# A change to a kernel

A Trainium2 kernel in Tile for eight cores. Each change is traced through the code before it is run; then its result is given, and at the end why.

## The inputs

From the reference program:

~~~python
kernel_name = 'mk_xattn_ffn_d1_seqx_r2_2a6144'
~~~

The reference program's inputs, by name, type and shape, before any split over the cores:

~~~text
x: bfloat16 [1, 4096, 512]
ctx_1024: bfloat16 [1, 3202, 512]
L0_xattn_Wk: bfloat16 [512, 512]
L0_xattn_Wv: bfloat16 [512, 512]
L0_xattn_bv: bfloat16 [512]
L0_xattn_Wq: bfloat16 [512, 512]
L0_xattn_bq: bfloat16 [512]
L0_xattn_Wo: bfloat16 [512, 512]
L0_xattn_bo: bfloat16 [512]
L0_ffn_w_router: bfloat16 [512, 16]
L0_ffn_w_fc: bfloat16 [16, 512, 256]
L0_ffn_w_gate: bfloat16 [16, 512, 256]
L0_ffn_w_proj: bfloat16 [16, 256, 512]
~~~

## The kernel

This version passes the check below.

~~~python
import contextlib
import numpy as np
import concourse.bass as bass
import concourse.tile as tile
from concourse import mybir
import ml_dtypes
from concourse.libnrt import PhysicalAddress, get_dma_mask_from_physical, logical_to_physical_core_id
from concourse.dve_ops import TENSOR_MUL_SAT, TENSOR_SCALAR_MUL_SAT
F32 = mybir.dt.float32
BF = mybir.dt.bfloat16
F16 = mybir.dt.float16
I32 = mybir.dt.int32
U32 = mybir.dt.uint32
AF = mybir.ActivationFunctionType
OP = mybir.AluOpType
GRP = [list(range(8))]
EPS = 1e-5
NK = 3202
BIG = 3.0e38
SCL = float(1.0 / np.sqrt(512.0))
def input_shard_spec():
    return {"x": (None, ("core_a", "core_b", "hbm"), None)}
def allgather(tc, every, mine, pattern):
    with tc.collective(replica_groups=GRP, shared_outs=[every], sems=1) as cc:
        (recv,) = cc.sems
        inc = cc.remote_dma_broadcast_einops(every, mine, remote_sem=recv, repeat=pattern)
        cc.wait_inc(recv, inc, acquire=[every])
def kernel(tc, ins, outs):
    nc = tc.nc
    PE_, ACT_, DVE_, POOL_, SP_ = (mybir.EngineType.PE, mybir.EngineType.Activation, mybir.EngineType.DVE, mybir.EngineType.Pool, mybir.EngineType.SP)
    AX = mybir.AxisListType.X
    g = lambda k: ins[k]
    x_d, ctx_d = g("x"), g("ctx_1024")
    Wk_d, Wq_d, Wv_d, Wo_d = [g("L0_xattn_" + n) for n in ("Wk", "Wq", "Wv", "Wo")]
    bq_d, bv_d, bo_d = [g("L0_xattn_" + n) for n in ("bq", "bv", "bo")]
    wr_d, wf_d, wg_d, wp_d = [g("L0_ffn_" + n) for n in ("w_router", "w_fc", "w_gate", "w_proj")]
    out_d = outs[0]
    idb_d = nc.inline_tensor(np.eye(128).astype(ml_dtypes.bfloat16), name="idb")
    ltri_d = nc.inline_tensor(np.triu(np.ones((128, 128)), 1).astype(ml_dtypes.bfloat16), name="ltri")
    pm_d = nc.inline_tensor(np.tril(np.ones((8, 8)), -1).astype(np.float32), name="pmask")
    pid = nc.sync.partition_id()
    own = nc.partition_id()
    es = contextlib.ExitStack()
    with es:
        pers = es.enter_context(tc.sbuf_pool(name="pers", bufs=1))
        kpool = es.enter_context(tc.sbuf_pool(name="kpool", bufs=1, side="right"))
        vstack = contextlib.ExitStack()
        vpool = vstack.enter_context(tc.sbuf_pool(name="vpool", bufs=1, side="right"))
        pst = contextlib.ExitStack()
        psum = pst.enter_context(tc.psum_pool(name="psum", bufs=1))
        def ps_mm():
            return psum.tile([128, 512], F32, name="mm", tag="mm", bufs=3)
        def ps_tp(shape, dt):
            return psum.tile(shape, dt, name="tp", tag="tp", bufs=2)
        def ps_acc():
            return psum.tile([128, 512], F32, name="acc", tag="acc", bufs=1)
        def ps_sm(shape):
            return psum.tile(shape, F32, name="sm", tag="sm", bufs=2)
        flip = [0]
        def act_copy(out, in_):
            nc.scalar.activation(out, in_, AF.Copy)
        def evac(out, in_):
            flip[0] ^= 1
            if flip[0]:
                nc.vector.tensor_copy(out, in_)
            else:
                act_copy(out, in_)
        def p_(shape, dt, name):
            return pers.tile(shape, dt, name=name)
        idb = p_([128, 128], BF, "idb_s")
        nc.sync.dma_start(out=idb[:], in_=idb_d[:, :])
        idh = p_([128, 128], F16, "idh_s")
        ltri = p_([128, 128], BF, "ltri_s")
        ones = p_([128, 128], BF, "ones_s")
        pmask = p_([128, 8], F32, "pmask_s")
        iota16 = p_([128, 16], F32, "iota16")
        qT = p_([128, 4, 512], F16, "qT")
        xb = p_([128, 4, 512], F32, "xb")
        wr = p_([128, 4, 16], BF, "wr")
        mhalf = p_([128, 1], F32, "mhalf")
        phalf = p_([128, 4], F32, "phalf")
        zero16 = p_([128, 16], F32, "zero16")
        iota = p_([128, 1024], F16, "iota")
        nc.vector.memset(mhalf[:], -0.5)
        nc.vector.memset(phalf[:], 0.5)
        nc.vector.memset(zero16[:], 0.0)
        csum = p_([128, 16], F32, "csum")
        xh = p_([128, 4, 512], F16, "xh")
        OH = p_([128, 4, 32], BF, "OH")
        p01 = p_([128, 4, 2], F32, "p01")
        aux = p_([128, 4, 2, 18], F16, "aux")
        cnt = p_([128, 32], F32, "cnt")
        rank = p_([128, 4, 32], F32, "rank")
        allc = p_([128, 8, 32], F32, "allc")
        K = kpool.tile([128, 8, 5, 402], F16, name="K", offset=0)
        V = vpool.tile([128, 8, 3, 512], F16, name="V")
        Vr = vpool.tile([128, 512], F16, name="Vr")
        Vl = vpool.tile([2, 8, 512], F16, name="Vl")
        with tc.sbuf_pool(name="st", bufs=1) as st:
            def s_(shape, dt, name):
                return st.tile(shape, dt, name=name)
            W = {n: s_([128, 4, 512], BF, "W" + n) for n in "kqvo"}
            def loadw(q, n, d):
                q.dma_start(out=W[n][:], in_=d[:, :].rearrange("(t p) d -> p t d", p=128))
            ctxs = s_([128, 3, 512], BF, "ctxs")
            ctxe = s_([18, 512], BF, "ctxe")
            loadw(nc.scalar, "k", Wk_d)
            nc.sync.dma_start(out=ctxs[:], in_=ctx_d[0, bass.ds(pid * 400, 384), :].rearrange("(t p) d -> p t d", p=128))
            nc.sync.dma_start(out=ctxe[:], in_=ctx_d[0, bass.ds(pid * 400 + 384, 18), :])
            bqv = s_([8, 128], BF, "bqv")
            nc.gpsimd.dma_start(out=bqv[0:4, :], in_=bq_d[:].rearrange("(t p) -> t p", p=128))
            nc.gpsimd.dma_start(out=bqv[4:8, :], in_=bv_d[:].rearrange("(t p) -> t p", p=128))
            loadw(nc.sync, "q", Wq_d)
            loadw(nc.sync, "v", Wv_d)
            loadw(nc.sync, "o", Wo_d)
            x_s = s_([128, 4, 512], BF, "x_s")
            nc.sync.dma_start(out=x_s[:], in_=x_d[0, :, :].rearrange("(t p) d -> p t d", p=128))
            bo_bc = s_([128, 512], BF, "bo_bc")
            nc.gpsimd.dma_start(out=bo_bc[:], in_=bo_d[:].rearrange("(o d) -> o d", o=1).broadcast_to([128, 512]))
            nc.sync.dma_start(out=pmask[:], in_=pm_d[bass.ds(pid, 1), :].broadcast_to([128, 8]))
            nc.sync.dma_start(out=ltri[:], in_=ltri_d[:, :])
            nc.sync.dma_start(out=wr[:], in_=wr_d[:, :].rearrange("(t p) e -> p t e", p=128))
            nc.vector.tensor_copy(idh[:], idb[:])
            nc.vector.memset(ones[:], 1.0)
            nc.gpsimd.iota(iota16[:], [[1, 16]], base=0, channel_multiplier=0, allow_small_or_imprecise_dtypes=True)
            nc.gpsimd.iota(iota[:], [[1, 1024]], base=0, channel_multiplier=0, allow_small_or_imprecise_dtypes=True)
            for k in range(2):
                nc.gpsimd.iota(aux[:, :, k, 16], [[128, 4]], base=0, channel_multiplier=1, allow_small_or_imprecise_dtypes=True)
            warm = ps_acc()
            def spin(n, w=128):
                for _ in range(n):
                    nc.tensor.matmul(warm[:, 0:w], ones[:], (ones if w == 128 else iota)[:, 0:w], start=True, stop=True)
            turn = [0]
            def st_tp(dt=BF):
                turn[0] += 1
                if turn[0] % 2:
                    return ps_tp([128, 512], dt)
                return psum.tile([128, 512], dt, name="mm", tag="mm", bufs=3)
            def tr4(dst, src, ev, dt=BF):
                for i in range(4):
                    tp = st_tp(dt)
                    for t in range(4):
                        nc.tensor.transpose(tp[:, t * 128 : (t + 1) * 128], src[:, t, i * 128 : (i + 1) * 128], (idb if dt == BF else idh)[:])
                    ev(dst[:, i, :], tp[:])
            vcopy = nc.vector.tensor_copy
            with tc.manual_schedule(engines={PE_, DVE_, ACT_}):
                spin(36)
                WkT = s_([128, 4, 512], BF, "WkT")
                tr4(WkT, W["k"], evac)
                ctxT = s_([128, 4, 402], BF, "ctxT")
                for dt in range(4):
                    tp = st_tp()
                    for t in range(3):
                        nc.tensor.transpose(tp[:, t * 128 : (t + 1) * 128], ctxs[:, t, dt * 128 : (dt + 1) * 128], idb[:])
                    nc.tensor.transpose(tp[:, 384:402], ctxe[:, dt * 128 : (dt + 1) * 128], idb[0:18, 0:18])
                    evac(ctxT[:, dt, :], tp[:, 0:402])
                bT = s_([128, 8], BF, "bT")
                brep = s_([128, 4, 128], BF, "brep")
                tp = ps_tp([128, 8], BF)
                nc.tensor.transpose(tp[:], bqv[:], idb[0:8, 0:8])
                vcopy(bT[:], tp[:])
                bTf = s_([128, 8], F32, "bTf")
                vcopy(bTf[:], tp[:])
                vcopy(brep[:], bT[:, 0:4].unsqueeze(2).broadcast_to([128, 4, 128]))
                K1T = s_([128, 4, 402], F16, "K1T")
                for et in range(4):
                    mm = ps_mm()
                    for dt in range(4):
                        nc.tensor.matmul(mm[:, 0:402], WkT[:, dt, et * 128 : (et + 1) * 128], ctxT[:, dt, :], start=dt == 0, stop=dt == 3)
                    vcopy(K1T[:, et, :], mm[:, 0:402])
                WvT = s_([128, 4, 512], BF, "WvT")
                tr4(WvT, W["v"], act_copy)
                mineK = s_([128, 5, 402], F16, "mineK")
                def k2(ct):
                    mm = ps_mm()
                    for et in range(4):
                        nc.tensor.matmul(mm[:, 0:402], W["q"][:, et, ct * 128 : (ct + 1) * 128], K1T[:, et, :], start=et == 0, stop=et == 3)
                    evac(mineK[:, ct, :], mm[:, 0:402])
                def bcast(cc, i, out, in_, pat):
                    inc = cc.remote_dma_broadcast_einops(out, in_, remote_sem=cc.sems[i], repeat=pat)
                    cc.wait_inc(cc.sems[i], inc, acquire=[out])
                with tc.collective(replica_groups=GRP, shared_outs=[K[:]], sems=2) as cc:
                    k2(0)
                    k2(1)
                    bcast(cc, 0, K[:, :, 0:2, :].rearrange("p r a k -> p r (a k)"), mineK[:, 0:2, :].rearrange("p a k -> p (a k)"), "R p f -> S p R f")
                    mm = ps_mm()
                    for i in range(4):
                        nc.tensor.matmul(mm[:, 0:402], brep[:, i, :], K1T[:, i, :], start=i == 0, stop=i == 3)
                    act_copy(mineK[:, 4, :], mm[:, 0:402])
                    k2(2)
                    k2(3)
                    bcast(cc, 1, K[:, :, 2:5, :].rearrange("p r a k -> p r (a k)"), mineK[:, 2:5, :].rearrange("p a k -> p (a k)"), "R p f -> S p R f")
                stt = s_([128, 4, 6], F32, "stt")
                mv = s_([128, 4, 2], F32, "mv")
                ve = s_([128, 4], F32, "ve")
                rstd = s_([128, 4], F32, "rstd")
                xn = s_([128, 4, 512], F16, "xn")
                for t in range(4):
                    nc.vector.bn_stats(stt[:, t, :], x_s[:, t, :])
                for t in range(4):
                    nc.vector.bn_aggr(mv[:, t, :], stt[:, t, :])
                nc.vector.tensor_scalar(ve[:], mv[:, :, 1], EPS, None, OP.add)
                nc.gpsimd.tensor_tensor(rstd[:], ve[:], mhalf[:].broadcast_to([128, 4]), OP.pow)
                for t in range(4):
                    nc.gpsimd.tensor_tensor(xb[:, t, :], x_s[:, t, :], bo_bc[:], OP.add)
                V1T = s_([128, 4, 402], F16, "V1T")
                for et in range(4):
                    mm = ps_mm()
                    for dt in range(4):
                        nc.tensor.matmul(mm[:, 0:402], WvT[:, dt, et * 128 : (et + 1) * 128], ctxT[:, dt, :], start=dt == 0, stop=dt == 3)
                    if et % 2:
                        nc.scalar.activation(V1T[:, et, :], mm[:, 0:402], AF.Identity, bias=bTf[:, 4 + et : 5 + et])
                    else:
                        nc.vector.tensor_scalar(V1T[:, et, :], mm[:, 0:402], bTf[:, 4 + et : 5 + et], None, OP.add)
                WoT = s_([128, 4, 512], BF, "WoT")
                tr4(WoT, W["o"], evac)
                for t in range(4):
                    nc.vector.tensor_scalar(xn[:, t, :], x_s[:, t, :], mv[:, t, 0:1], rstd[:, t : t + 1], OP.subtract, OP.mult)
                mineV = s_([128, 3, 512], F16, "mineV")
                mineE = s_([18, 512], F16, "mineE")
                for t in range(4):
                    m = (128, 128, 128, 18)[t]
                    lo = t * 128
                    mm = ps_mm()
                    for et in range(4):
                        nc.tensor.matmul(mm[0:m, :], V1T[:, et, lo : lo + m], WoT[:, et, :], start=et == 0, stop=et == 3)
                    evac(mineV[:, t, :] if t < 3 else mineE[:], mm[0:m, :])
                with tc.collective(replica_groups=GRP, shared_outs=[V[:], Vr[:], Vl[:]], sems=3) as cc:
                    bcast(cc, 0, V[:].rearrange("p r a k -> p r (a k)"), mineV[:].rearrange("p a k -> p (a k)"), "R p f -> S p R f")
                    bcast(cc, 1, Vr[:], mineE[0:16, :], "R p f -> S (R p) f")
                    bcast(cc, 2, Vl[:], mineE[16:18, :], "R p f -> S p R f")
                tr4(qT, xn, evac, F16)
                sm = ps_sm([128, 16])
                for ct in range(4):
                    nc.tensor.matmul(sm[:], ones[:], wr[:, ct, :], start=ct == 0, stop=ct == 3)
                vcopy(csum[:], sm[:])
        ews = es.enter_context(tc.sbuf_pool(name="ew", bufs=1))
        wf = ews.tile([128, 16, 4, 256], BF, name="wf")
        wg = ews.tile([128, 16, 4, 256], BF, name="wg")
        for e in range(0, 16, 4):
            nc.sync.dma_start(out=wg[:, e : e + 4, :, :], in_=wg_d[e : e + 4, :, :].rearrange("e (t p) h -> p e t h", p=128))
            nc.sync.dma_start(out=wf[:, e : e + 4, :, :], in_=wf_d[e : e + 4, :, :].rearrange("e (t p) h -> p e t h", p=128))
        at_stack = contextlib.ExitStack()
        at = at_stack.enter_context(tc.sbuf_pool(name="at", bufs=1, side="right"))
        def t_(shape, dt, name, bufs=1):
            return at.tile(shape, dt, name=name, tag=name, bufs=bufs)
        st_ = [dict() for _ in range(4)]
        def S_init(t):
            st_[t]["srow"] = t_([128, NK], F32, "srow", 2)
            st_[t]["mx"] = t_([128, 8], F32, "mx", 2)
        def S_chunk(t, R):
            srow, mx = st_[t]["srow"], st_[t]["mx"]
            w = 402 if R == 7 else 400
            mm = ps_mm()
            for ct in range(4):
                nc.tensor.matmul(mm[:, 0:w], qT[:, ct, t * 128 : (t + 1) * 128], K[:, R, ct, 0:w], start=ct == 0, stop=ct == 3)
            nc.vector.tensor_tensor_reduce(srow[:, R * 400 : R * 400 + w], mm[:, 0:w], K[:, R, 4, 0:w], 1.0, -3.0e38, OP.add, OP.max, mx[:, R : R + 1])
        def softmax(t):
            srow, mx = st_[t]["srow"], st_[t]["mx"]
            nb = t_([128, 1], F32, "nb", 2)
            m1 = t_([128, 1], F32, "m1", 2)
            nc.vector.reduce_max(m1[:], mx[:], axis=AX)
            nc.vector.tensor_scalar(nb[:], m1[:], -SCL, None, OP.mult)
            P = t_([128, NK], F16, "P", 2)
            l = t_([128, 1], F32, "l", 2)
            nc.scalar.activation(P[:], srow[:], AF.Exp, bias=nb[:], scale=SCL, accum_out=l[:])
            Prem = t_([128, 128], F16, "Prem", 2)
            nc.gpsimd.tensor_copy(Prem[:].rearrange("p (r k) -> p r k", k=16), P[:, 0:3200].rearrange("p (r k) -> p r k", k=400)[:, :, 384:400])
            bl = [(P[:, R * 400 + i * 128 : R * 400 + (i + 1) * 128], V[:, R, i, :], 128) for R in range(8) for i in range(3)]
            bl += [(Prem[:], Vr[:], 128), (P[:, 3200:3202], Vl[:, 7, :], 2)]
            st_[t].update(l=l, bl=bl, PT=[None] * 4)
        def T(t, b):
            bl = st_[t]["bl"][b * 8 : b * 8 + 8]
            tp = ps_tp([128, 8, 128], F16)
            PT = t_([128, 8, 128], F16, "PT", 4)
            for j, (pa, _, m) in enumerate(bl):
                nc.tensor.transpose(tp[0:m, j, :], pa, idh[:])
            if b == 3:
                nc.vector.tensor_copy(PT[:, 0, :], tp[:, 0, :])
                nc.vector.tensor_copy(PT[0:2, 1, :], tp[0:2, 1, :])
            else:
                nc.vector.tensor_copy(PT[:], tp[:])
            st_[t]["PT"][b] = PT
        def PV(t, b):
            if b == 0:
                st_[t]["acc"] = ps_acc()
            acc, PT = st_[t]["acc"], st_[t]["PT"][b]
            for j, (_, va, m) in enumerate(st_[t]["bl"][b * 8 : b * 8 + 8]):
                nc.tensor.matmul(acc[:], PT[0:m, j, :], va, start=b == 0 and j == 0, stop=b == 3 and j == 1)
        def post(t):
            x2 = xb[:, t, :]
            rl = t_([128, 1], F32, "rl", 2)
            nc.vector.reciprocal(rl[:], st_[t]["l"][:])
            nc.vector.scalar_tensor_tensor(x2, st_[t]["acc"][:], rl[:], x2, OP.mult, OP.add)
            xhi = t_([128, 512], F16, "xhi")
            act_copy(xhi[:], x2)
            s6 = t_([128, 6], F32, "s6", 2)
            mv2 = t_([128, 2], F32, "mv2", 2)
            r2 = t_([128, 1], F32, "r2", 2)
            nm = t_([128, 1], F32, "nm", 2)
            nmr = t_([128, 1], F32, "nmr", 2)
            nc.vector.bn_stats(s6[:], x2)
            nc.vector.bn_aggr(mv2[:], s6[:])
            v2e = t_([128, 1], F32, "v2e", 2)
            nc.vector.tensor_scalar(v2e[:], mv2[:, 1:2], EPS, None, OP.add)
            nc.gpsimd.tensor_tensor(r2[:], v2e[:], mhalf[:], OP.pow)
            nc.vector.tensor_scalar(nm[:], mv2[:, 0:1], -1.0, None, OP.mult)
            nc.gpsimd.tensor_tensor(nmr[:], nm[:], r2[:], OP.mult)
            nc.scalar.activation(xh[:, t, :], x2, AF.Identity, bias=nmr[:], scale=r2[:])
            st_[t].update(xhi=xhi, r2=r2, nm=nm)
        def RT_T(t):
            d = st_[t]
            tp = ps_tp([128, 4, 128], F16)
            for i in range(4):
                nc.tensor.transpose(tp[:, i, :], d["xhi"][:, i * 128 : (i + 1) * 128], idh[:])
            d["xhT"] = t_([128, 4, 128], F16, "xhT")
            nc.vector.tensor_copy(d["xhT"][:], tp[:])
        def RT_L(t):
            d = st_[t]
            lg = ps_sm([128, 16])
            for i in range(4):
                nc.tensor.matmul(lg[:], d["xhT"][:, i, :], wr[:, i, :], start=i == 0, stop=i == 3)
            lgs = t_([128, 16], F32, "lgs", 2)
            t8 = t_([128, 8], F32, "t8", 2)
            ix = t_([128, 8], U32, "ix", 2)
            ixf = t_([128, 2], F32, "ixf", 2)
            nmx = t_([128, 1], F32, "nmx", 2)
            e16 = t_([128, 16], F32, "e16", 2)
            z = t_([128, 1], F32, "z", 2)
            e2 = t_([128, 1], F32, "e2", 2)
            nc.vector.scalar_tensor_tensor(lgs[:], csum[:], d["nm"][:], lg[:], OP.mult, OP.add)
            nc.vector.max(t8[:], lgs[:])
            nc.vector.max_index(ix[:], t8[:], lgs[:])
            nc.vector.tensor_copy(ixf[:], ix[:, 0:2])
            nc.vector.tensor_tensor(OH[:, t, :].rearrange("p (k e) -> p k e", k=2), iota16[:].unsqueeze(1).broadcast_to([128, 2, 16]), ixf[:].unsqueeze(2).broadcast_to([128, 2, 16]), OP.is_equal)
            nc.vector.tensor_scalar(nmx[:], t8[:, 0:1], d["r2"][:], -1.0, OP.mult, OP.mult)
            nc.scalar.activation(e16[:], lgs[:], AF.Exp, bias=nmx[:], scale=d["r2"][:], accum_out=z[:])
            nc.scalar.activation(e2[:], t8[:, 1:2], AF.Exp, bias=nmx[:], scale=d["r2"][:])
            d.update(z=z, e2=e2)
        def RT_R(t):
            d = st_[t]
            rp = ps_sm([128, 32])
            for t2 in range(t):
                nc.tensor.matmul(rp[:], ones[:], OH[:, t2, :], start=t2 == 0, stop=False)
            nc.tensor.matmul(rp[:], ltri[:], OH[:, t, :], start=t == 0, stop=True)
            nc.vector.tensor_copy(rank[:, t, :], rp[:])
            nc.vector.reciprocal(p01[:, t, 0:1], d["z"][:])
            nc.vector.tensor_tensor(p01[:, t, 1:2], d["e2"][:], p01[:, t, 0:1], OP.mult)
        with tc.manual_schedule(engines={PE_, DVE_, ACT_}):
            S_init(0)
            for R in range(8):
                S_chunk(0, R)
            softmax(0)
            for t in range(3):
                S_init(t + 1)
                for R in range(8):
                    S_chunk(t + 1, R)
                    if t > 0 and R == 1:
                        RT_T(t - 1)
                    if t > 0 and R == 2:
                        RT_L(t - 1)
                    if t > 0 and R == 4:
                        RT_R(t - 1)
                    if R == 5:
                        T(t, 0)
                    if R == 6:
                        T(t, 1)
                softmax(t + 1)
                T(t, 2)
                PV(t, 0)
                T(t, 3)
                PV(t, 1)
                PV(t, 2)
                if t == 2:
                    T(3, 0)
                PV(t, 3)
                post(t)
            T(3, 1)
            PV(3, 0)
            T(3, 2)
            RT_T(2)
            PV(3, 1)
            T(3, 3)
            RT_L(2)
            PV(3, 2)
            RT_R(2)
            PV(3, 3)
            post(3)
            wp = kpool.tile([128, 16, 2, 512], BF, name="wp", offset=0)
            for e in range(0, 16, 4):
                nc.sync.dma_start(out=wp[:, e : e + 4, :, :], in_=wp_d[e : e + 4, :, :].rearrange("e (t p) h -> p e t h", p=128))
            tabl = t_([128, 1], F32, "tabl")
            warm = ps_mm()
            spin(7, 512)
            RT_T(3)
            spin(3, 512)
            RT_L(3)
            spin(5, 512)
            cps = ps_sm([128, 32])
            for t in range(4):
                nc.tensor.matmul(cps[:], ones[:], OH[:, t, :], start=t == 0, stop=t == 3)
            nc.vector.tensor_copy(cnt[:], cps[:])
            RT_R(3)
            nc.scalar.activation(tabl[:], mhalf[:], AF.Silu)
            spin(12, 512)
        allgather(tc, allc[:], cnt[:], "R p f -> S p R f")
        pst.close()
        at_stack.close()
        vstack.close()
        mo = es.enter_context(tc.sbuf_pool(name="mo", bufs=1, side="right"))
        al = es.enter_context(tc.sbuf_pool(name="al", bufs=1, side="right"))
        def m_(shape, dt, name, bufs=1):
            return mo.tile(shape, dt, name=name, tag=name, bufs=bufs)
        n_e = m_([128, 16], F32, "n_e")
        inc = m_([128, 16], F32, "inc")
        lbase = m_([128, 32], F32, "lbase")
        nc.vector.tensor_tensor(n_e[:], cnt[:, 0:16], cnt[:, 16:32], OP.add)
        nc.vector.tensor_tensor_scan(inc[:], n_e[:], zero16[:], 0.0, OP.add, OP.add)
        nc.vector.tensor_tensor(lbase[:, 0:16], inc[:], n_e[:], OP.subtract)
        nc.vector.tensor_tensor(lbase[:, 16:32], lbase[:, 0:16], cnt[:, 0:16], OP.add)
        def pick(base, name):
            a = m_([128, 4, 32], F32, name + "a")
            o = m_([128, 4, 2], F32, name)
            nc.vector.tensor_tensor(a[:], rank[:], base[:].unsqueeze(1).broadcast_to([128, 4, 32]), OP.add)
            nc.vector.tensor_tensor(a[:], a[:], OH[:], OP.mult)
            nc.vector.tensor_reduce(o[:].rearrange("p t k -> p (t k)"), a[:].rearrange("p t (k e) -> p (t k) e", k=2), axis=AX, op=OP.add)
            return o
        sl = pick(lbase, "sl")
        offi = m_([1, 16, 2], I32, "offi")
        nc.vector.tensor_copy(offi[:, :, 0], lbase[0:1, 0:16])
        nc.vector.tensor_scalar(offi[:, :, 1], n_e[0:1, :], 1.0, None, OP.max)
        S = al.tile([128, 8, 1024], F16, name="S", offset=0)
        Sd = al.tile([128, 4, 1024], F16, name="Sd", offset=16384)
        XgF = m_([128, 8192], BF, "Xg")
        Xg = XgF[:, 0:6144].rearrange("p (c n) -> p c n", c=4)
        PwT = m_([128, 8, 512], BF, "PwT")
        sel = m_([128, 8, 16], BF, "sel")
        with tc.psum_pool(name="psd", bufs=1) as psd:
            for t in range(4):
                for k in range(2):
                    nc.vector.tensor_scalar(S[:, t * 2 + k, :], iota[:], sl[:, t, k : k + 1], None, OP.is_equal)
                nc.vector.tensor_tensor(Sd[:, t, :], S[:, t * 2, :], S[:, t * 2 + 1, :], OP.add)
            dps = {}
            for ch in range(2):
                for ct in range(4):
                    dps[ch, ct] = psd.tile([128, 512], F32, name="dp", tag="dp", bufs=6)
            def disp(ch, ct, t):
                nc.tensor.matmul(dps[ch, ct][:], xh[:, t, ct * 128 : (ct + 1) * 128], Sd[:, t, ch * 512 : (ch + 1) * 512], start=t == 0, stop=t == 3)
            base = m_([128, 32], F32, "base")
            tmpc = m_([128, 8, 32], F32, "tmpc")
            tot0 = m_([128, 16], F32, "tot0")
            nc.vector.tensor_tensor(tmpc[:], allc[:], pmask[:].unsqueeze(2).broadcast_to([128, 8, 32]), OP.mult)
            nc.vector.tensor_reduce(base[:], tmpc[:].rearrange("p r e -> p e r"), axis=AX, op=OP.add)
            nc.vector.tensor_reduce(tot0[:], allc[:, :, 0:16].rearrange("p r e -> p e r"), axis=AX, op=OP.add)
            nc.vector.tensor_tensor(base[:, 16:32], base[:, 16:32], tot0[:], OP.add)
            gp = pick(base, "gp")
            pk = m_([128, 4, 2], F32, "pk")
            pd = m_([128, 4, 2], F32, "pd")
            i511 = m_([128, 4, 2], F32, "i511")
            OH4 = OH[:].rearrange("p t (k e) -> p t k e", k=2)
            nc.vector.tensor_scalar(i511[:], gp[:], 511.0, None, OP.is_equal)
            nc.vector.scalar_tensor_tensor(pk[:], gp[:], 512.0, p01[:], OP.is_lt, OP.mult)
            nc.vector.tensor_tensor(pd[:], p01[:], pk[:], OP.subtract)
            nc.vector.tensor_tensor(aux[:, :, :, 0:16], OH4, i511[:].unsqueeze(3).broadcast_to([128, 4, 2, 16]), OP.mult)
            nc.vector.tensor_copy(aux[:, :, :, 17], pk[:])
            axp = psd.tile([128, 8, 18], F32, name="axp", tag="sm", bufs=2)
            with tc.manual_schedule(engines={PE_}):
                for t in range(4):
                    for ct in range(4):
                        disp(0, ct, t)
                for ct in range(4):
                    act_copy(Xg[:, ct, 0:512], dps[0, ct][:])
                for ct in range(4):
                    for t in range(4):
                        disp(1, ct, t)
                    act_copy(Xg[:, ct, 512:1024], dps[1, ct][:])
                    if ct == 1:
                        for s in range(8):
                            for i in range(8):
                                nc.tensor.matmul(axp[:, s, :], S[:, i, s * 128 : (s + 1) * 128], aux[:, i // 2, i % 2, :], start=i == 0, stop=i == 7)
            axs = m_([128, 8, 2], F32, "axs")
            nc.vector.tensor_copy(axs[:], axp[:, :, 16:18])
            nc.vector.tensor_copy(sel[:], axp[:, :, 0:16])
            for s in range(8):
                nc.gpsimd.tensor_scalar(PwT[:, s, :], iota[:, 0:512], axs[:, s, 0:1], axs[:, s, 1:2], OP.is_equal, OP.mult)
            dt2 = m_([128, 4, 2, 16], F32, "dt2")
            D8 = m_([128, 4, 8, 16], BF, "D8")
            D8T = m_([128, 4, 128], BF, "D8T")
            nc.gpsimd.tensor_tensor(dt2[:], OH4, pd[:].unsqueeze(3).broadcast_to([128, 4, 2, 16]), OP.mult)
            nc.gpsimd.tensor_tensor(dt2[:, :, 0, :], dt2[:, :, 0, :], dt2[:, :, 1, :], OP.add)
            nc.gpsimd.tensor_copy(D8[:], dt2[:, :, 0, :].unsqueeze(2).broadcast_to([128, 4, 8, 16]))
            tpd = psd.tile([128, 4, 128], BF, name="tpd", tag="sm", bufs=2)
            for t in range(4):
                nc.tensor.transpose(tpd[:, t, :], D8[:, t, :, :].rearrange("p r e -> p (r e)"), idb[:])
            act_copy(D8T[:], tpd[:])
        oT = m_([128, 4, 1536], BF, "oT")
        hT = m_([128, 2, 2, 512], BF, "hT")
        hs = m_([128, 4, 512], BF, "hs")
        xp = es.enter_context(tc.sbuf_pool(name="xp", bufs=1, side="right"))
        Xe = al.tile([128, 4, 4, 512], BF, name="Xe", offset=0)
        with tc.psum_pool(name="psf", bufs=1) as psf:
            pgf = psf.tile([128, 4, 512], F32, name="pgf")
            pout = psf.tile([128, 4, 512], F32, name="pout")
            s_xa, s_xd, s_g, s_f, s_sg, s_h, s_p, s_o = [tc.alloc_semaphore(n) for n in ("s_xa", "s_xd", "s_g", "s_f", "s_sg", "s_h", "s_p", "s_o")]
            done = {(s_xa, 8): [XgF], (s_xd, 8): [XgF], (s_g, 16): [Xe, wg], (s_f, 16): [Xe, wf], (s_sg, 16): [], (s_h, 16): [pgf, hs],
                    (s_p, 16): [hT, wp, offi], (s_o, 16): [pout, oT, offi]}
            def regs(eng, e2):
                _, v = nc.values_load_multi_w_load_instructions(offi[0:1, e2 * 2 : e2 * 2 + 2, :].rearrange("p e v -> p (e v)"), engines=(eng,), min_val=0, max_val=1024, skip_runtime_bounds_check_because="prefix sums of at most 1024 pairs")
                return [(v[0], v[1]), (v[2], v[3])]
            with tc.tile_critical(name="ffn", done=done):
                pinfo = {}
                def ready(e):
                    if e % 2 == 0:
                        pinfo[e], pinfo[e + 1] = regs(PE_, e // 2)
                    n = pinfo[e][1]
                    sr = nc.tensor.shape_register(e % 8)
                    nc.tensor.move_shape([sr], [[(1, n), (1, 1), (1, 1), (1, 1)]])
                    pinfo[e] = sr
                def up(e, bank, w, sem):
                    sr = pinfo[e]
                    for ht in range(2):
                        for ct in range(4):
                            i = nc.tensor.matmul(pgf[:, bank + ht, :].shape_from_register(sr), w[:, e, ct, ht * 128 : (ht + 1) * 128], Xe[:, 1 + e % 3, ct, :].shape_from_register(sr), start=ct == 0, stop=ct == 3)
                    i.then_inc(sem, 1)
                def gate(e):
                    ready(e)
                    nc.tensor.wait_ge((s_xa, s_xd)[e % 2], e // 2 + 1)
                    if e > 0:
                        nc.tensor.wait_ge(s_sg, e)
                    up(e, 0, wg, s_g)
                def fc(e):
                    if e > 0:
                        nc.tensor.wait_ge(s_h, e)
                    up(e, 2, wf, s_f)
                def proj(e):
                    sr = pinfo[e]
                    nc.tensor.wait_ge(s_h, e + 1)
                    if e > 0:
                        nc.tensor.wait_ge(s_o, e)
                    for et in range(4):
                        for ht in range(2):
                            i = nc.tensor.matmul(pout[:, et, :].shape_from_register(sr), wp[:, e, ht, et * 128 : (et + 1) * 128], hT[:, e % 2, ht, :].shape_from_register(sr), start=ht == 0, stop=ht == 1)
                    i.then_inc(s_p, 1)
                gate(0)
                fc(0)
                gate(1)
                for e in range(1, 16):
                    fc(e)
                    proj(e - 1)
                    if e < 15:
                        gate(e + 1)
                proj(15)
                ac = nc.scalar
                ainfo = {}
                def aready(e):
                    if e % 2 == 0:
                        ainfo[e], ainfo[e + 1] = regs(ACT_, e // 2)
                    off, n = ainfo[e]
                    sr = [ac.shape_register(4 * (e % 8) + j) for j in range(3)]
                    sh = [[(1, n), (512, 2), (1, 1), (1, 1)]]
                    if e % 2 == 0:
                        sh += [[(1, n), (off, 2), (1536, 4), (1, 1)], [(1, n), (2048 * (1 + e % 3), 2), (512, 4), (1, 1)]]
                    ac.move_shape(sr[: len(sh)], sh)
                    ainfo[e] = sr
                def acopy(e):
                    aready(e)
                    aready(e + 1)
                    sr = ainfo[e]
                    if e > 0:
                        ac.wait_ge(s_xa, e // 2)
                    if e > 2:
                        ac.wait_ge(s_f, e - 2)
                    ac.activation(Xe[:].rearrange("p a c n -> p (a c n)").shape_from_register(sr[2]), XgF[:].shape_from_register(sr[1]), AF.Copy).then_inc(s_xa, 1)
                acopy(0)
                acopy(2)
                for e in range(16):
                    s1 = ainfo[e][0]
                    ac.wait_ge(s_g, e + 1)
                    ac.activation(hs[:, e % 2 * 2 : e % 2 * 2 + 2, :].shape_from_register(s1), pgf[:, 0:2, :].shape_from_register(s1), AF.Silu).then_inc(s_sg, 1)
                    if e % 2 == 1 and e + 3 < 16:
                        acopy(e + 3)
                en = nc.vector
                dinfo = {}
                def dready(e):
                    if e % 2 == 0:
                        dinfo[e], dinfo[e + 1] = regs(DVE_, e // 2)
                    off, n = dinfo[e]
                    sr = [en.shape_register(4 * (e % 8) + j) for j in range(3)]
                    en.move_shape(sr, [[(1, n), (1, 1), (1, 1), (1, 1)], [(1, n), (512, 4), (1, 1), (1, 1)], [(1, n), (1536, 4), (1, 1), (1, 1)]])
                    dinfo[e] = (off, sr)
                def dcopy(e):
                    off, sr = dinfo[e]
                    if e > 2:
                        en.wait_ge(s_f, e - 2)
                    en.custom_op(TENSOR_SCALAR_MUL_SAT, out=Xe[:, 1 + e % 3, :, :].shape_from_register(sr[1]), in0=Xg[:, :, bass.ds(off, 512)].shape_from_register(sr[2]), s0=1.0, s1=1.0, imm2=BIG).then_inc(s_xd, 1)
                def place(e):
                    off, sr = dinfo[e]
                    en.wait_ge(s_p, e + 1)
                    en.custom_op(TENSOR_SCALAR_MUL_SAT, out=oT[:, :, bass.ds(off, 512)].shape_from_register(sr[2]), in0=pout[:, :, :].shape_from_register(sr[1]), s0=1.0, s1=1.0, imm2=BIG).then_inc(s_o, 1)
                for e in range(4):
                    dready(e)
                dcopy(1)
                for e in range(16):
                    s1 = dinfo[e][1][0]
                    h2 = e % 2 * 2
                    en.wait_ge(s_sg, e + 1)
                    en.wait_ge(s_f, e + 1)
                    for ht in range(2):
                        i = en.custom_op(TENSOR_MUL_SAT, out=hT[:, e % 2, ht, :].shape_from_register(s1), in0=hs[:, h2 + ht, :].shape_from_register(s1), in1=pgf[:, 2 + ht, :].shape_from_register(s1), s0=BIG, s1=-BIG)
                    i.then_inc(s_h, 1)
                    if e > 0:
                        place(e - 1)
                    if e % 2 == 0 and e + 3 < 16:
                        dcopy(e + 3)
                    if e % 2 == 1 and e + 3 < 16:
                        dready(e + 3)
                        dready(e + 4)
                place(15)
        psum3 = es.enter_context(tc.psum_pool(name="psum3", bufs=1))
        eo = xp.tile([128, 8, 512], BF, name="eo", offset=0)
        yo = hs
        ally = al.tile([128, 4, 7, 512], BF, name="ally", offset=0)
        cy = [None] * 4
        def C(t):
            cy[t] = psum3.tile([128, 512], F32, name="cy", tag="cy", bufs=4)
            for s in range(8):
                nc.tensor.matmul(cy[t][:], PwT[:, s, t * 128 : (t + 1) * 128], eo[:, s, :], start=s == 0, stop=False)
        def D(t):
            nc.tensor.matmul(cy[t][:], D8T[:, t, :], Ra[:], start=False, stop=True)
            nc.vector.tensor_tensor(yo[:, t, :], cy[t][:], xb[:, t, :], OP.add)
        with tc.manual_schedule(engines={PE_}):
            rps = psum3.tile([16, 512], F32, name="rps", tag="rps", bufs=1)
            for s in range(8):
                tp = psum3.tile([128, 512], BF, name="tp3", tag="tp3", bufs=3)
                for et in range(4):
                    nc.tensor.transpose(tp[:, et * 128 : (et + 1) * 128], oT[:, et, s * 128 : (s + 1) * 128], idb[:])
                evac(eo[:, s, :], tp[:])
                if s > 0:
                    nc.tensor.matmul(rps[:], sel[:, s - 1, :], eo[:, s - 1, :], start=s == 1, stop=False)
            nc.tensor.matmul(rps[:], sel[:, 7, :], eo[:, 7, :], start=False, stop=True)
            Rm = m_([16, 512], BF, "Rm")
            act_copy(Rm[:], rps[:])
            Ra = m_([128, 512], BF, "Ra")
            allgather(tc, Ra[:], Rm[:], "R e f -> S (R e) f")
            C(0)
            C(1)
            D(0)
            C(2)
            D(1)
            C(3)
            D(2)
            D(3)
        with tc.collective(replica_groups=GRP, shared_outs=[ally[:]], sems=4) as cc:
            for arm in tc.SwitchCoreId([POOL_], n=128):
                rk = arm.logical % 8
                dst = logical_to_physical_core_id(arm.logical - rk, 0)
                to = PhysicalAddress.from_phys(dst, node_id=arm.pa.node_id)
                mask = get_dma_mask_from_physical(arm.pa.phys, dst)
                if rk == 0:
                    cc.wait_entry_barrier(synchronizes=[])
                else:
                    for t in range(4):
                        cc.remote_dma(ally[:, t, rk - 1, :], yo[:, t, :], remote_sem=cc.sems[t], pid=to.pnc, routing_id=to.rid, dma_engine_mask=mask)
            with tc.If(own == 0):
                view = out_d[0, :, :].rearrange("(r t p) f -> t p r f", t=4, p=128)
                for t in range(4):
                    nc.scalar.dma_start(out=out_d[0, t * 128 : (t + 1) * 128, :], in_=yo[:, t, :])
                    cc.wait_inc(cc.sems[t], 80, acquire=[ally[:, t, :, :]])
                    nc.sync.dma_start(out=view[t, :, 1:8, :], in_=ally[:, t, :, :])
~~~

## The check

Each version is built for the chip and then run in the instruction-level simulator with its race detector on. The run must end, and the outputs must be finite and agree with the reference within bounds. A version can fail by a data race, a semaphore race, a deadlock, NaN or inf, wrong values, a read of memory that it has not written, or a refusal by the build. The simulator fills memory that was never written with NaN and refuses most reads of bytes that still belong to an earlier tile. Tile gives a tile its slot at its first write; tiles of one tag take their slots in the order in which the code first writes them, while other ready work may be reordered; a deadlock over slots is found when the kernel is built. The race detector takes semaphore waits and drains, with what follows from them, as order. Queue order serves between TensorE's matmuls and transposes, except in the row-tile case below; on another engine it does not order a compute instruction's write after an earlier compute instruction's read, whatever the distance. It also counts as data races, when nothing orders them, two engines on one PSUM bank and 32-partition quadrant, reads included; two matmuls from different row tiles of one tiling mode into one bank and quadrant; and two Pool instructions in which different Q7 cores both read or both write the same 16 partitions, the cores being counted from each operand's start partition. A wait on an engine's compute instruction covers its earlier compute instructions. Most reads of SBUF or PSUM bytes last written under another tensor's name are refused, padding included.

## Change 1, to the kernel above

~~~diff
--- before.py
+++ after.py
@@ -482,7 +482,7 @@
             nc.vector.tensor_copy(axs[:], axp[:, :, 16:18])
             nc.vector.tensor_copy(sel[:], axp[:, :, 0:16])
             for s in range(8):
-                nc.gpsimd.tensor_scalar(PwT[:, s, :], iota[:, 0:512], axs[:, s, 0:1], axs[:, s, 1:2], OP.is_equal, OP.mult)
+                nc.vector.tensor_scalar(PwT[:, s, :], iota[:, 0:512], axs[:, s, 0:1], axs[:, s, 1:2], OP.is_equal, OP.mult)
             dt2 = m_([128, 4, 2, 16], F32, "dt2")
             D8 = m_([128, 4, 8, 16], BF, "D8")
             D8T = m_([128, 4, 128], BF, "D8T")
@@ -502,7 +502,7 @@
             pgf = psf.tile([128, 4, 512], F32, name="pgf")
             pout = psf.tile([128, 4, 512], F32, name="pout")
             s_xa, s_xd, s_g, s_f, s_sg, s_h, s_p, s_o = [tc.alloc_semaphore(n) for n in ("s_xa", "s_xd", "s_g", "s_f", "s_sg", "s_h", "s_p", "s_o")]
-            done = {(s_xa, 8): [XgF], (s_xd, 8): [XgF], (s_g, 16): [Xe, wg], (s_f, 16): [Xe, wf], (s_sg, 16): [], (s_h, 16): [pgf, hs],
+            done = {(s_xa, 8): [XgF], (s_xd, 8): [XgF], (s_g, 16): [Xe, wg], (s_f, 32): [Xe, wf], (s_sg, 16): [], (s_h, 32): [pgf, hs],
                     (s_p, 16): [hT, wp, offi], (s_o, 16): [pout, oT, offi]}
             def regs(eng, e2):
                 _, v = nc.values_load_multi_w_load_instructions(offi[0:1, e2 * 2 : e2 * 2 + 2, :].rearrange("p e v -> p (e v)"), engines=(eng,), min_val=0, max_val=1024, skip_runtime_bounds_check_because="prefix sums of at most 1024 pairs")
@@ -519,9 +519,12 @@
                 def up(e, bank, w, sem):
                     sr = pinfo[e]
                     for ht in range(2):
+                        if bank and e > 0:
+                            nc.tensor.wait_ge(s_h, 2 * e - 1 + ht)
                         for ct in range(4):
                             i = nc.tensor.matmul(pgf[:, bank + ht, :].shape_from_register(sr), w[:, e, ct, ht * 128 : (ht + 1) * 128], Xe[:, 1 + e % 3, ct, :].shape_from_register(sr), start=ct == 0, stop=ct == 3)
-                    i.then_inc(sem, 1)
+                        if bank or ht:
+                            i.then_inc(sem, 1)
                 def gate(e):
                     ready(e)
                     nc.tensor.wait_ge((s_xa, s_xd)[e % 2], e // 2 + 1)
@@ -529,12 +532,10 @@
                         nc.tensor.wait_ge(s_sg, e)
                     up(e, 0, wg, s_g)
                 def fc(e):
-                    if e > 0:
-                        nc.tensor.wait_ge(s_h, e)
                     up(e, 2, wf, s_f)
                 def proj(e):
                     sr = pinfo[e]
-                    nc.tensor.wait_ge(s_h, e + 1)
+                    nc.tensor.wait_ge(s_h, 2 * e + 2)
                     if e > 0:
                         nc.tensor.wait_ge(s_o, e)
                     for et in range(4):
@@ -549,7 +550,11 @@
                     proj(e - 1)
                     if e < 15:
                         gate(e + 1)
+                for i in range(9):
+                    nc.tensor.matmul(pgf[:, 0, :], ones[:], iota[:, 0:512], start=True, stop=True)
                 proj(15)
+                for i in range(5):
+                    nc.tensor.matmul(pgf[:, 0, :], ones[:], iota[:, 0:512], start=True, stop=True)
                 ac = nc.scalar
                 ainfo = {}
                 def aready(e):
@@ -569,7 +574,7 @@
                     if e > 0:
                         ac.wait_ge(s_xa, e // 2)
                     if e > 2:
-                        ac.wait_ge(s_f, e - 2)
+                        ac.wait_ge(s_f, 2 * e - 4)
                     ac.activation(Xe[:].rearrange("p a c n -> p (a c n)").shape_from_register(sr[2]), XgF[:].shape_from_register(sr[1]), AF.Copy).then_inc(s_xa, 1)
                 acopy(0)
                 acopy(2)
@@ -591,7 +596,7 @@
                 def dcopy(e):
                     off, sr = dinfo[e]
                     if e > 2:
-                        en.wait_ge(s_f, e - 2)
+                        en.wait_ge(s_f, 2 * e - 4)
                     en.custom_op(TENSOR_SCALAR_MUL_SAT, out=Xe[:, 1 + e % 3, :, :].shape_from_register(sr[1]), in0=Xg[:, :, bass.ds(off, 512)].shape_from_register(sr[2]), s0=1.0, s1=1.0, imm2=BIG).then_inc(s_xd, 1)
                 def place(e):
                     off, sr = dinfo[e]
@@ -604,10 +609,9 @@
                     s1 = dinfo[e][1][0]
                     h2 = e % 2 * 2
                     en.wait_ge(s_sg, e + 1)
-                    en.wait_ge(s_f, e + 1)
                     for ht in range(2):
-                        i = en.custom_op(TENSOR_MUL_SAT, out=hT[:, e % 2, ht, :].shape_from_register(s1), in0=hs[:, h2 + ht, :].shape_from_register(s1), in1=pgf[:, 2 + ht, :].shape_from_register(s1), s0=BIG, s1=-BIG)
-                    i.then_inc(s_h, 1)
+                        en.wait_ge(s_f, 2 * e + ht + 1)
+                        en.custom_op(TENSOR_MUL_SAT, out=hT[:, e % 2, ht, :].shape_from_register(s1), in0=hs[:, h2 + ht, :].shape_from_register(s1), in1=pgf[:, 2 + ht, :].shape_from_register(s1), s0=BIG, s1=-BIG).then_inc(s_h, 1)
                     if e > 0:
                         place(e - 1)
                     if e % 2 == 0 and e + 3 < 16:
@@ -630,14 +634,17 @@
             nc.vector.tensor_tensor(yo[:, t, :], cy[t][:], xb[:, t, :], OP.add)
         with tc.manual_schedule(engines={PE_}):
             rps = psum3.tile([16, 512], F32, name="rps", tag="rps", bufs=1)
+            def rmm(s):
+                nc.tensor.matmul(rps[:], sel[:, s, :], eo[:, s, :], start=s == 0, stop=s == 7)
             for s in range(8):
                 tp = psum3.tile([128, 512], BF, name="tp3", tag="tp3", bufs=3)
                 for et in range(4):
                     nc.tensor.transpose(tp[:, et * 128 : (et + 1) * 128], oT[:, et, s * 128 : (s + 1) * 128], idb[:])
                 evac(eo[:, s, :], tp[:])
-                if s > 0:
-                    nc.tensor.matmul(rps[:], sel[:, s - 1, :], eo[:, s - 1, :], start=s == 1, stop=False)
-            nc.tensor.matmul(rps[:], sel[:, 7, :], eo[:, 7, :], start=False, stop=True)
+                if s > 2:
+                    rmm(s - 3)
+            for s in range(5, 8):
+                rmm(s)
             Rm = m_([16, 512], BF, "Rm")
             act_copy(Rm[:], rps[:])
             Ra = m_([128, 512], BF, "Ra")
~~~

### Trace

1. The hunks, in order.
 - PwT: eight `tensor_scalar` ops move from Pool to Vector; they read iota and axs and write PwT.
 - `done`: s_f is now keyed 32 and s_h 32.
 - `up`: for bank 2 a per-half wait on s_h; the increment falls per half for bank 2 and once for bank 0.
 - `fc`: its wait is removed. `proj` waits s_h at 2e+2.
 - After the loop: nine matmuls into `pgf[:, 0, :]` before `proj(15)` and five after it, reading ones and iota.
 - `acopy`, `dcopy`: the s_f wait becomes 2e-4.
 - DVE loop: an s_f wait and an s_h increment for each half.
 - `rmm`: the rps matmuls run three trips behind the transposes.

2. PwT on Vector. The operands are iota F16, two F32 scalar columns of axs, and a BF output, all in SBUF, which Vector may read and write. axs is written just before by `nc.vector.tensor_copy(axs[:], axp[:, :, 16:18])`; a Vector read straight after a Vector write needs a semaphore, and this is outside the critical block, where Tile generates the waits. The two scalars share F32, as the Trainium skill requires of scalar pairs. Closed.

3. Increment counts. With bank 0, `if bank or ht` holds only at ht = 1, so s_g gains 1 per expert, 16 in all. With bank 2 it holds at both halves, so s_f gains 2 per expert, 32 in all. On DVE each half increments s_h, 32 in all. These agree with `done`.

4. Could the fc waits deadlock? fc(0) has no wait. fc(1) waits s_h >= 1 for half 0 and >= 2 for half 1; DVE's trip 0 supplies both after s_f >= 1 and 2, given by fc(0). fc(8) waits 15 and 16, which are trip 7's increments. fc(15) waits 29 and 30, which are trip 14's. proj(14) waits 30, proj(15) waits 32, the latter being trip 15's second half. Trip 15 needs s_sg 16, s_f 31 and 32, all from earlier PE and ACT work. No cycle.

5. Does the half-wise handshake protect banks 2 and 3? pgf is [128, 4, 512] F32, so each middle index is one 2 KiB bank. DVE reads bank 2 of expert e after s_f = 2e+1 while PE may be writing bank 3: different banks. PE rewrites bank 2 for e+1 after s_h = 2e+1, which the DVE read of that bank posts. Bank 3 follows with 2e+2. Sound.

6. Other buffers under the new counts.
 - Xe slot for e: the last reader is fc(e-3), whose second half brings s_f to 2(e-3)+2 = 2e-4, the value waited for. At e = 3 that is 2, after fc(0).
 - hs half e % 2 is read by the multiplies of e-2; silu(e) waits s_g e+1, from gate(e), which PE issues after fc(e-1), which waited s_h 2e-2. That covers trip e-2.
 - hT[e % 2] was read by proj(e-2); DVE's place(e-2) in trip e-1 waited s_p e-1. Covered.

7. Nine matmuls before `proj(15)`: what else touches pgf bank 0 then? The last reader is ACT's `ac.activation(hs[...], pgf[:, 0:2, :]..., AF.Silu).then_inc(s_sg, 1)` at e = 15. It begins after `ac.wait_ge(s_g, e + 1)`, that is 16, posted by gate(15). Every earlier overwrite of bank 0 is preceded by gate's `nc.tensor.wait_ge(s_sg, e)`, but gate(16) does not exist, and the new loop has no wait of its own.

8. Which PE waits fall between gate(15) and those nine? The loop issues gate(15) at the end of trip e = 14. Trip e = 15 issues fc(15) with s_h >= 29 and 30, then proj(14) with s_h >= 30 and s_o >= 14.
 - s_h 30 is the second multiply of expert 14, whose DVE trip waited s_sg >= 15 only, that is silu(14).
 - s_o 14 is place(13), done in DVE trip 14; it says nothing of silu(15) either.
 - The first wait implying s_sg 16 is proj(15)'s s_h >= 32, since DVE trip 15 begins with `en.wait_ge(s_sg, e + 1)`. It comes after the nine matmuls.
 So from gate(15) both silu(15) on ACT and the nine matmuls on PE go forward, with no path from the read to the write.

9. Does anything close this? PE's queue order binds TensorE instructions only. Tile adds no waits here: the code sits inside `tc.tile_critical`, and its ordering is the hand-written semaphores. About sixteen matmuls of fc(15) and proj(14) lie between, which may make silu(15) finish first in time, but distance is not order. The Trainium skill also says that a TensorE write and a ScalarE read in one bank and quadrant at once is a PSUM collision. Both operands start at partition 0 and span 128 partitions, so the quadrants are the same. The overlap also has real bytes: columns 0 to n-1 of bank 0, when n is at least 1, as `offi` clamps it with `OP.max`.

10. The five matmuls after `proj(15)`: s_h >= 32 was waited for, so silu(15) is finished; the bank is idle. Their completion is not in `done`, but psum3's tiles there are first written by PE, in queue order. ones and iota are not listed in `done` either; whether the builder objects cannot be read from the printed lines. Their bytes were written long before and are not rewritten. The BF by F16 pair was already used by `spin(7, 512)`.

11. The rps hunk. rmm(0) to rmm(4) run in trips 3 to 7, then 5, 6, 7; start only at s = 0, stop at 7. The group owns its bank (rps 1, tp3 3, cy 4, eight in all), so the transposes cannot clear its bits. Each rmm reads an eo row already evacuated in program order, with Tile supplying the wait. Closed.

12. Weighing. The count changes hold together, and the sums and Vector move are sound. One fault remains: the nine matmuls overwrite pgf bank 0 with no order after silu(15)'s read. It exists on every schedule as an unordered pair, and the race detector should report it; wrong values would need the timing to go badly as well. A data race is the forecast.

Verdict before the run: it fails with a data race (chance of passing: 4 in 100).

### Result

The version failed with a data race.

~~~text
concourse.bass_interp.WorkerRaceCondition: Worker process crashed during simulation: 1 (exit code 1), 2 (exit code 1), 3 (exit code 1), 4 (exit code 1), 5 (exit code 1), 6 (exit code 1), 7 (exit code 1), 8 (exit code 1)
Worker 1 raised bass_rust.PsumBankConflict: PSUM bank conflict (core 0): PE WRITE(pgf_1487) and the earlier Activation READ(pgf_1487) both use PSUM bank 0, partitions 0-31, and nothing orders them: the earlier instruction is Activation instruction #74 and engine PE is only synchronized with Activation instructions through #73. Two engines may not access one 2048-byte PSUM bank within the same 32-partition quadrant at the same time, reads included and whether or not their bytes overlap (here partitions 0-127 on Activation and 0-127 on PE): the bank is one single-ported RAM per partition and the [cut]
Prior Instruction I-2385 : ACT Activation wait:S[s_g]>=16 out=[dt.bfloat16@hs_1479_set+1024:[[2048, 128], [1, 1024]]$shape28] in=[dt.float32@pgf_1487_set:[[2048, 128], [1, 1024]]$shape28, 0, 1, 0] func=ActivationFunctionType.Silu  update:S[s_sg]++1 layer=timed_kernel
Current Instruction I-2077 :  PE Matmult out=[dt.float32@pgf_1487_set:[[2048, 128], [1, 512]]] in=[dt.float16@iota_128_set:[[1024, 128], [1, 512]], dt.bfloat16@ones_s_119_set:[[128, 128], [1, 128]]] start_tensor_calc=True stop_tensor_calc=True tile_size=(128, 128) tile_position=(0, 0)  layer=timed_kernel
Prior Instruction Traceback:
File "kernel.py", line 584, in kernel
ac.activation(hs[:, e % 2 * 2 : e % 2 * 2 + 2, :].shape_from_register(s1), pgf[:, 0:2, :].shape_from_register(s1), AF.Silu).then_inc(s_sg, 1)
~~~

## Trying a fix

Steps 7 and 8 found this fault. Activation instruction #74 is silu(15), waiting `S[s_g]>=16`; the PE write reads `iota` and `ones` into `pgf` bank 0, from `for i in range(9):`. PE is synchronized only through #73. A wait for s_sg at 16 must precede that loop; the later five matmuls already follow s_h 32.

~~~diff
--- before.py
+++ after.py
@@ -551,4 +551,5 @@
                     if e < 15:
                         gate(e + 1)
+                nc.tensor.wait_ge(s_sg, 16)
                 for i in range(9):
                     nc.tensor.matmul(pgf[:, 0, :], ones[:], iota[:, 0:512], start=True, stop=True)
~~~

The wait counts silu(15)'s own increment, so its read of banks 0 and 1 precedes all nine writes. It cannot deadlock: silu(15) needs s_g 16 from gate(15), issued earlier on PE, and s_sg ends at exactly 16. What remains is a hidden fault after the critical block, where `done` does not mention the five last matmuls; PE queue order into psum3 should cover them. A pass is likely. Chance of passing: 91 in 100.

The patched version passed the check.

The run confirms that the wait for s_sg 16 clears the reported conflict and that the build and race detector accept the rest; the patched version was not run on a chip. The patch cures the fault. It gives up the overlap of the nine matmuls with silu(15), and keeps every line of the change. The five later matmuls need no mending, since `proj(15)` has already waited for s_h 32.

## Why change 1 failed

The rule is on the PSUM page of the Trainium skill: two engines may not use one bank and quadrant at once. Before the change, each later write of bank 0 came through `gate(e)`, whose `wait_ge(s_sg, e)` orders it after the Silu of e-1, and after `gate(15)` nothing in the critical block wrote that bank. The chip neither arbitrates nor stalls; whether the accesses really overlap there is a matter of timing, but the hazard is real.

The trace in hindsight. The forecast was right. Steps 7 and 8 decided it, and both hold. Recounted: s_f 32, s_h 32, s_g 16, `proj(15)` waiting for 32, all as the trace has them. Step 9's "sixteen matmuls" recounts as 8 for fc(15) plus 8 for proj(14). Step 10 left open whether the builder objects to `ones` and `iota` inside the block; the first run reached simulation, so the build accepted them, and the patched version passed with both still in place. It also keeps what steps 2 to 6 and 11 describe unchanged, which settles those parts for the check, together with the rest of the change and not each alone.

To carry over. When filler matmuls are added inside a hand-synchronised block, find each other engine's last access, read or write, to the PSUM bank and quadrants they write, and check that the waits already passed on PE imply those exact accesses, especially after the loop's last trip, where the usual next-iteration wait is missing.
